# A change to a kernel

A Trainium2 kernel in Tile. Each change is traced through the code before it is run; then its result is given, and at the end why.

## The inputs

From the reference program:

~~~python
kernel_name = 'mk_xattn_ffn_d2_seqx_r4_1a9d7b'
~~~

The reference program's inputs, by name, type and shape:

~~~text
x: float32 [4, 512, 512]
ctx_1024: float32 [4, 512, 256]
L0_xattn_in_proj_w: float32 [512, 256]
L0_xattn_conv_w: float32 [512, 4]
L0_xattn_conv_b: float32 [512]
L0_xattn_x_proj_w: float32 [48, 512]
L0_xattn_dt_proj_w: float32 [512, 16]
L0_xattn_dt_proj_b: float32 [512]
L0_xattn_A_log: float32 [512, 16]
L0_xattn_D: float32 [512]
L0_ffn_gate_weight: float32 [64, 512]
L0_ffn_gate_up_proj: float32 [64, 384, 512]
L0_ffn_down_proj: float32 [64, 512, 192]
L0_ffn_similarity: float32 [64, 64]
L1_xattn_Wq: float32 [512, 2048]
L1_xattn_Wk: float32 [256, 2048]
L1_xattn_Wv: float32 [256, 2048]
L1_xattn_Wo: float32 [2048, 512]
L1_xattn_gq: float32 [128]
L1_xattn_gk: float32 [128]
L1_ffn_w1: float32 [2048, 512]
L1_ffn_w2: float32 [512, 2048]
~~~

## The kernel

This version passes the check below.

~~~python
from contextlib import ExitStack
import concourse.bass as bass
import concourse.tile as tile
from concourse import mybir
from concourse._compat import with_exitstack
from concourse.masks import make_identity
F32 = mybir.dt.float32
F16 = mybir.dt.float16
BF16 = mybir.dt.bfloat16
I32 = mybir.dt.int32
U32 = mybir.dt.uint32
AF = mybir.ActivationFunctionType
ALU = mybir.AluOpType
AX = mybir.AxisListType
PSUM = bass.MemoryType.PSUM
DRAM = bass.MemoryType.DRAM
P = 128
B, S, DM = 4, 512, 512
NT = B * S // P
NC = DM // P
CTX = 256
EPS = 1e-5
DS, DC, DR = 16, 4, 16
NG = 4
E, TOPK, SEL, FI = 64, 8, 4, 192
THRESH = 0.5
FH = FI // 2
NB = (B * S * TOPK + E * (P - 1)) // P
H, HD = 16, 128
HG = 4
DH = 2048
RESET = 1e30
MAGIC = 12582912.0
class Common:
    def __init__(self, tc, pool):
        nc = tc.nc
        self.tc, self.nc = tc, nc
        self.ident = pool.tile([P, P], F32, name="ident")
        make_identity(nc, self.ident)
        self.ones = pool.tile([P, P], F32, name="ones")
        nc.vector.memset(self.ones, 1.0)
def rsqrt(nc, pool, out, v, tag):
    shape = list(out.shape)
    r = pool.tile(shape, F32, name=f"rs_r_{tag}", tag=f"rs_r_{tag}")
    t = pool.tile(shape, F32, name=f"rs_t_{tag}", tag=f"rs_t_{tag}")
    nc.scalar.activation(t, v, AF.Sqrt)
    nc.vector.reciprocal(r, t)
    nc.vector.tensor_tensor(t, r, r, ALU.mult)
    nc.vector.tensor_tensor(t, t, v, ALU.mult)
    nc.vector.tensor_scalar(t, t, -0.5, 1.5, ALU.mult, ALU.add)
    nc.vector.tensor_tensor(out, r, t, ALU.mult)
def layernorm_stats(nc, pool, xs, tag):
    n = len(xs)
    mv = pool.tile([P, n, 2], F32, name=f"mv_{tag}", tag=f"mv_{tag}")
    for i, x in enumerate(xs):
        st = pool.tile([P, 6], F32, name=f"st_{tag}", tag=f"st_{tag}")
        nc.vector.bn_stats(st, x)
        nc.vector.bn_aggr(mv[:, i, :], st)
    ve = pool.tile([P, n], F32, name=f"ve_{tag}", tag=f"ve_{tag}")
    nc.vector.tensor_scalar(ve, mv[:, :, 1], EPS, None, ALU.add)
    rstd = pool.tile([P, n], F32, name=f"rstd_{tag}", tag=f"rstd_{tag}")
    rsqrt(nc, pool, rstd, ve, tag)
    return mv, rstd
@with_exitstack
def ssm_phase(ctx, cm, x_all, w):
    tc, nc = cm.tc, cm.nc
    pool = {n: ctx.enter_context(tc.tile_pool(name=f"a_p{n}", bufs=n)) for n in (1, 2, 3, 4, 5, 6)}
    cp = ctx.enter_context(tc.tile_pool(name="a_const", bufs=1))
    small = ctx.enter_context(tc.tile_pool(name="a_small", bufs=2))
    dp = ctx.enter_context(tc.tile_pool(name="a_dram", bufs=1, space=DRAM))
    ps = ctx.enter_context(tc.tile_pool(name="a_ps", bufs=1, space=PSUM))
    pda = ctx.enter_context(tc.tile_pool(name="a_pda", bufs=2, space=PSUM))
    KC = CTX // P
    NP = DS // 2
    R = 64
    wcv_dram = dp.tile([P, KC, DC, DM], F32, name="wcv_dram")
    winT = pool[4].tile([P, KC, DM], F32, name="winT", tag="bb")
    nc.scalar.dma_start(winT, w["in_proj_wT"].rearrange("(k p) e -> p k e", p=P))
    cw = pool[4].tile([P, DC, DM], F32, name="cw", tag="cb")
    nc.scalar.dma_start(cw, w["conv_wT"].unsqueeze(0).to_broadcast([P, DC, DM]))
    wcv = []
    for k, tag in enumerate(("bb", "cb")):
        t = pool[4].tile([P, DC, DM], F32, name=f"wcv{k}", tag=tag)
        nc.vector.tensor_tensor(t, winT[:, k:k + 1, :].to_broadcast([P, DC, DM]), cw, ALU.mult)
        wcv.append(t)
    vecs = {}
    for n in ("conv_b", "D"):
        t = vecs[n] = cp.tile([P, NC], F32, name=f"v_{n}")
        nc.scalar.dma_start(t, w[n])
    negA = cp.tile([P, NC, DS], F32, name="negA")
    nc.scalar.dma_start(negA, w["A_log"].rearrange("(c p) n -> p c n", p=P))
    xpT = cp.tile([P, NC, R], F32, name="xpT")
    nc.vector.memset(xpT[:, :, DR:R // 2], 0.0)
    for at, rows_ in ((slice(0, DR), slice(0, DR)), (slice(R // 2, R), slice(DR, DR + 2 * DS))):
        nc.scalar.dma_start(xpT[:, :, at],
                            w["x_proj_wT"][:, rows_].rearrange("(c p) k -> p c k", p=P))
    dtT = cp.tile([DR + 1, DM], F32, name="dtT")
    nc.scalar.dma_start(dtT[0:DR, :], w["dt_proj_wT"])
    nc.scalar.dma_start(dtT[DR:, :], w["dt_proj_b"])
    nc.scalar.activation(negA, negA, AF.Exp)
    nc.vector.tensor_scalar(negA, negA, -1.0, -1e-27, ALU.mult, ALU.min)
    half = cp.tile([P, NC], F32, name="half")
    nc.vector.memset(half, -0.5)
    bc_dram = dp.tile([B, R // 2, S], F32, name="bc_dram")
    st = {}
    def load_ctx(b):
        t = pool[2].tile([P, KC, S + DC - 1], F32, name="ctxb")
        nc.vector.memset(t[:, :, 0:DC - 1], 0.0)
        nc.sync.dma_start(t[:, :, DC - 1:],
                          w["ctxT"][:, b * S:(b + 1) * S].rearrange("(k p) s -> p k s", p=P))
        st[b] = dict(ctx=t, u=[], gz=[], delta=[], du=[], bb=[], cb=[],
                     mv=small.tile([P, NC, 2], F32, name="mv"))
    def load_wcv(b, c):
        t = pool[2].tile([P, KC, DC, P], F32, name="wcvc")
        nc.sync.dma_start(t, wcv_dram[:, :, :, c * P:(c + 1) * P])
        st[b]["w"] = lambda k, j: t[:, k, j, :]
    def conv(b, c, parts):
        s = st[b]
        if 0 in parts:
            s["pin"] = ps.tile([P, S], F32, name="pin")
        for i in parts:
            k, j = divmod(i, DC)
            nc.tensor.matmul(s["pin"], s["w"](k, j), s["ctx"][:, k, j:j + S], start=i == 0,
                             stop=i == KC * DC - 1)
    def take_conv(b, c):
        u = pool[6].tile([P, S], F32, name="u")
        nc.scalar.activation(u, st[b]["pin"], AF.Identity, bias=vecs["conv_b"][:, c:c + 1])
        st[b]["u"].append(u)
    def silu_u(b):
        for u in st[b]["u"]:
            nc.scalar.activation(u, u, AF.Silu)
    def stats(b, c):
        sts = small.tile([P, 6], F32, name="st_a")
        nc.vector.bn_stats(sts, x_all[:, b * NC + c, :])
        nc.vector.bn_aggr(st[b]["mv"][:, c, :], sts)
    def norm(b):
        s = st[b]
        ve = small.tile([P, NC], F32, name="ve_a")
        nc.gpsimd.tensor_scalar(ve, s["mv"][:, :, 1], EPS, None, ALU.add)
        s["rstd"] = small.tile([P, NC], F32, name="rstd_a")
        nc.gpsimd.tensor_tensor(s["rstd"], ve, half, ALU.pow)
        s["nmr"] = small.tile([P, NC], F32, name="nmr")
        nc.vector.scalar_tensor_tensor(s["nmr"], s["mv"][:, :, 0], -1.0, s["rstd"], ALU.mult,
                                       ALU.mult)
    def silu_gz(b):
        s = st[b]
        for c in range(NC):
            gz = pool[5].tile([P, S], F32, name="gz")
            nc.scalar.activation(gz, x_all[:, b * NC + c, :], AF.Silu, bias=s["nmr"][:, c:c + 1],
                                 scale=s["rstd"][:, c:c + 1])
            s["gz"].append(gz)
    def project(b):
        pd = st[b]["pd"] = ps.tile([R, S], F32, name="pd", tag="pa")
        for c in range(NC):
            nc.tensor.matmul(pd, xpT[:, c, :], st[b]["u"][c], start=c == 0, stop=c == NC - 1)
    def take_project(b):
        xd = st[b]["xd"] = pool[1].tile([R, S], F32, name="xd")
        nc.scalar.activation(xd, st[b]["pd"], AF.Identity, bias=cm.ident[0:R, DR:DR + 1])
        nc.sync.dma_start(bc_dram[b], xd[R // 2:, :])
    def rows(b, g):
        for name, row in (("bb", g * NG), ("cb", DS + g * NG)):
            t = pool[4].tile([P, NG, S], F32, name=name, tag=name)
            nc.sync.dma_start(
                t, bc_dram[b, row:row + NG, :].unsqueeze(0).to_broadcast([P, NG, S]))
            st[b][name].append(t)
    def steps_a(b, c):
        s = st[b]
        pdt = s["pdt"] = ps.tile([P, S], F32, name="pdt", tag="pa")
        nc.tensor.matmul(pdt, dtT[:, c * P:(c + 1) * P], s["xd"][0:DR + 1, :], start=True,
                         stop=True)
        e, wt, ln = (pool[1].tile([P, S], F32, name=n) for n in ("e", "wt", "ln"))
        s["e"], s["wt"], s["ln"] = e, wt, ln
        nc.scalar.activation(e, pdt, AF.Abs)
        nc.scalar.activation(e, e, AF.Exp, scale=-1.0)
        nc.scalar.activation(wt, e, AF.Identity, bias=cm.ones[:, 0:1])
        nc.scalar.activation(ln, wt, AF.Ln)
    def steps_b(b, c):
        s = st[b]
        e, wt, ln = s["e"], s["wt"], s["ln"]
        nc.vector.scalar_tensor_tensor(e, wt, 1.0, e, ALU.subtract, ALU.subtract)
        nc.vector.tensor_tensor(e, ln, e, ALU.subtract)
        delta = pool[5].tile([P, S], F32, name="delta")
        nc.vector.scalar_tensor_tensor(delta, s["pdt"], 0.0, e, ALU.max, ALU.add)
        du = pool[5].tile([P, S], F32, name="du")
        nc.gpsimd.tensor_tensor(du, delta, s["u"][c], ALU.mult)
        nc.gpsimd.memset(delta[:, 0:1], RESET)
        s["delta"].append(delta)
        s["du"].append(du)
    seq = [(b, c, i) for b in range(B) for c in range(NC) for i in range(NP)]
    dBus, dAs, hcs, yTs = {}, {}, {}, {}
    def inputs(q):
        if q < len(seq):
            b, c, i = seq[q]
            j = i % 2 * 2
            dBus[q] = pool[3].tile([P, 2, S], F32, name="dBu")
            nc.gpsimd.tensor_tensor(dBus[q], st[b]["bb"][i // 2][:, j:j + 2, :],
                                    st[b]["du"][c].unsqueeze(1).to_broadcast([P, 2, S]), ALU.mult)
    def decays(q):
        if q < len(seq):
            b, c, i = seq[q]
            dAs[q] = pda.tile([P, 2, S], F32, name="dA")
            for j in range(2):
                n = 2 * i + j
                nc.scalar.activation(dAs[q][:, j, :], st[b]["delta"][c], AF.Exp,
                                     scale=negA[:, c, n:n + 1])
    def scan(q):
        b, c, i = seq[q]
        j = i % 2 * 2
        cb = st[b]["cb"][i // 2][:, j:j + 2, :]
        hc = hcs[q] = pool[4].tile([P, 2, S], F32, name="hc")
        dA, dBu = dAs.pop(q), dBus.pop(q)
        on_pool = i % 2 == 0 and i < 6 + c % 2
        h = hc if on_pool else dA
        flat = [t.rearrange("p a s -> p (a s)") for t in (h, dA, dBu)]
        nc.vector.tensor_tensor_scan(*flat, 0.0, ALU.mult, ALU.add)
        (nc.gpsimd if on_pool else nc.vector).tensor_tensor(hc, h, cb, ALU.mult)
    def turn_onto(yT, t, first, last):
        for lc in range(NC):
            nc.tensor.matmul(yT[:, lc, :], t[:, lc * P:(lc + 1) * P], cm.ident,
                             is_transpose=True, start=first and lc == 0, stop=last,
                             skip_group_check=True)
    def sums(q):
        if q < 0:
            return
        b, c, i = seq[q]
        if i == 0:
            yTs[b, c] = ps.tile([P, NC, P], F32, name="yT")
        hc = hcs.pop(q)
        for j in range(2):
            turn_onto(yTs[b, c], hc[:, j, :], i == 0 and j == 0, i == NP - 1 and j == 1)
        if i == 4:
            turn_onto(yTs[b, c], st[b]["Du"], False, False)
    def gate(b, c):
        s = st[b]
        s["Du"] = pool[1].tile([P, S], F32, name="Du")
        nc.scalar.activation(s["Du"], s["u"][c], AF.Copy, scale=vecs["D"][:, c:c + 1])
        pg = ps.tile([P, NC, P], F32, name="pgz", tag="pa")
        for lc in range(NC):
            nc.tensor.transpose(pg[:, lc, :], s["gz"][c][:, lc * P:(lc + 1) * P], cm.ident)
        s["pgz"] = pg
    def take_gate(b, c):
        s = st[b]
        s["gzT"] = pool[1].tile([P, NC, P], F32, name="gzT")
        nc.scalar.copy(s["gzT"], s["pgz"])
    def result(b, c):
        t = pool[1].tile([P, NC, P], F32, name="yg")
        nc.vector.tensor_tensor(t, yTs.pop((b, c)), st[b]["gzT"], ALU.mult)
        xv = x_all[:, b * NC:(b + 1) * NC, c * P:(c + 1) * P]
        nc.gpsimd.tensor_tensor(xv, xv, t, ALU.add)
    def ahead(b, s):
        if s == 0:
            load_ctx(b)
            load_wcv(b, 0)
        if s % 4 == 0 and 4 <= s <= 16:
            take_conv(b, s // 4 - 1)
        if s < 16:
            conv(b, s // 4, (s % 4 * 2, s % 4 * 2 + 1))
            if s % 4 == 2 and s < 12:
                stw = st[b]["w"]
                load_wcv(b, s // 4 + 1)
                st[b]["w"], st[b]["w2"] = stw, st[b]["w"]
            if s % 4 == 3 and s < 12:
                st[b]["w"] = st[b]["w2"]
        if s in (12, 13, 14, 15):
            stats(b, s - 12)
        if s == 16:
            norm(b)
        if s == 17:
            silu_u(b)
        if s == 18:
            project(b)
        if s == 19:
            take_project(b)
        if s in (20, 22, 25, 27):
            steps_a(b, (20, 22, 25, 27).index(s))
        if s in (21, 23, 26, 28):
            steps_b(b, (21, 23, 26, 28).index(s))
        if s == 24:
            silu_gz(b)
        if s in (26, 28, 30, 31):
            rows(b, (26, 28, 30, 31).index(s))
    load_ctx(0)
    for c in range(NC):
        stats(0, c)
    norm(0)
    for c in range(NC):
        st[0]["w"] = lambda k, j: wcv[k][:, j, c * P:(c + 1) * P]
        conv(0, c, range(KC * DC))
        take_conv(0, c)
    for k in range(KC):
        nc.sync.dma_start(wcv_dram[:, k], wcv[k])
    silu_u(0)
    project(0)
    take_project(0)
    silu_gz(0)
    for g in range(DS // NG):
        rows(0, g)
    for c in range(NC):
        steps_a(0, c)
        steps_b(0, c)
        if c == 0:
            decays(0)
            inputs(0)
            inputs(1)
    SL = NC * NP
    for q, (b, c, i) in enumerate(seq):
        inputs(q + 2)
        decays(q + 1)
        if i == 1 and q > 1:
            result(*seq[q - 2][:2])
        scan(q)
        if b + 1 < B:
            ahead(b + 1, q % SL)
        if i == 2:
            gate(b, c)
        if i == 3:
            take_gate(b, c)
        sums(q - 1)
    sums(len(seq) - 1)
    result(B - 1, NC - 1)
def bmid(ap, n):
    return ap.unsqueeze(1).to_broadcast([ap.shape[0], n, ap.shape[1]])
@with_exitstack
def moe_phase(ctx, cm, x_all, w):
    tc, nc = cm.tc, cm.nc
    keep = ctx.enter_context(tc.tile_pool(name="b_keep", bufs=1))
    dp = ctx.enter_context(tc.tile_pool(name="b_dram", bufs=1, space=DRAM))
    xn_dram = dp.tile([B * S, DM], F32, name="xn_dram")
    y_dram = dp.tile([NB * P, DM], F32, name="y_dram")
    wk = keep.tile([P, NT, TOPK], F32, name="wk")
    pos = keep.tile([P, NT, TOPK], I32, name="pos")
    tok = keep.tile([P, NB], I32, name="tok")
    gidx = keep.tile([P, NB], I32, name="gidx")
    didx = keep.tile([P, NB], I32, name="didx")
    route(cm, x_all, w, xn_dram, wk, pos, tok, gidx, didx)
    experts(cm, w, xn_dram, y_dram, tok, gidx, didx)
    with tc.tile_pool(name="b_comb", bufs=8) as gp:
        for t in range(NT):
            for k in range(TOPK):
                yg = gp.tile([P, DM], F32, name="yg")
                nc.gpsimd.indirect_dma_start(
                    out=yg, out_offset=None, in_=y_dram[:, :],
                    in_offset=bass.IndirectOffsetOnAxis(ap=pos[:, t, k:k + 1], axis=0))
                nc.vector.scalar_tensor_tensor(x_all[:, t, :], yg, wk[:, t, k:k + 1],
                                               x_all[:, t, :], ALU.mult, ALU.add)
@with_exitstack
def route(ctx, cm, x_all, w, xn_dram, wk, pos, tok, gidx, didx):
    tc, nc = cm.tc, cm.nc
    cp = ctx.enter_context(tc.tile_pool(name="r_const", bufs=1))
    p2 = ctx.enter_context(tc.tile_pool(name="r_p2", bufs=2))
    p4 = ctx.enter_context(tc.tile_pool(name="r_p4", bufs=4))
    ps = ctx.enter_context(tc.tile_pool(name="r_ps", bufs=2, space=PSUM))
    p1 = ctx.enter_context(tc.tile_pool(name="r_p1", bufs=1, space=PSUM))
    vec, gp = nc.vector, nc.gpsimd
    gwT = cp.tile([P, NC, E], F32, name="gwT")
    nc.sync.dma_start(gwT, w["gate_wT"].rearrange("(c p) e -> p c e", p=P))
    sim = cp.tile([E, E], F32, name="sim")
    nc.sync.dma_start(sim, w["similarity"])
    def iota(shape, name, pattern, base=0, mult=0):
        t = cp.tile(shape, I32, name=f"{name}_i")
        gp.iota(t, pattern=pattern, base=base, channel_multiplier=mult)
        return t
    def as_float(t, name, dtype=F32):
        f = cp.tile(list(t.shape), dtype, name=name)
        vec.tensor_copy(f, t)
        return f
    iota_e = as_float(iota([P, E], "iota_e", [[1, E]]), "iota_e")
    iota_b = iota([P, NB], "iota_b", [[1, NB]])
    iota_b32, iota_b16 = as_float(iota_b, "iota_b32"), as_float(iota_b, "iota_b16", F16)
    iota_p16 = as_float(iota([P, P], "iota_p", [[1, P]]), "iota_p16", F16)
    tokf = as_float(iota([P, NT], "tokf", [[P, NT]], mult=1), "tokf")
    lane = as_float(iota([P, 1], "lane", [[0, 1]], mult=1), "lane")
    before = cp.tile([P, P], F32, name="before")
    upto = cp.tile([P, P], F32, name="upto")
    for t, op in ((before, ALU.is_gt), (upto, ALU.is_ge)):
        gp.affine_select(out=t, in_=cm.ones, pattern=[[1, P]], compare_op=op, fill=0.0, base=0,
                         channel_multiplier=-1)
    gp.affine_select(out=sim, in_=sim, pattern=[[1, E]], compare_op=ALU.not_equal, fill=1.0,
                     base=0, channel_multiplier=-1)
    mv, rstd = layernorm_stats(nc, cp, [x_all[:, t, :] for t in range(NT)], "b")
    top = cp.tile([P, NT, TOPK], F32, name="top")
    idx = cp.tile([P, NT, TOPK], U32, name="idx")
    for t in range(NT):
        xn = p2.tile([P, DM], F32, name="xn")
        vec.tensor_scalar(xn, x_all[:, t, :], mv[:, t, 0:1], rstd[:, t:t + 1],
                          ALU.subtract, ALU.mult)
        nc.sync.dma_start(xn_dram[t * P:(t + 1) * P, :], xn)
        pt = ps.tile([P, NC, P], F32, name="pt")
        for c in range(NC):
            nc.tensor.transpose(pt[:, c, :], xn[:, c * P:(c + 1) * P], cm.ident)
        xT = p2.tile([P, NC, P], F32, name="xT")
        nc.scalar.copy(xT, pt)
        pl = ps.tile([P, E], F32, name="pl")
        for c in range(NC):
            nc.tensor.matmul(pl, xT[:, c, :], gwT[:, c, :], start=c == 0, stop=c == NC - 1)
        nmx = p4.tile([P, 1], F32, name="nmx")
        vec.tensor_reduce(nmx, pl, AX.X, ALU.max, negate=True)
        probs = p4.tile([P, E], F32, name="probs")
        tot = p4.tile([P, 1], F32, name="tot")
        nc.scalar.activation(probs, pl, AF.Exp, bias=nmx, accum_out=tot)
        vec.reciprocal(tot, tot)
        vec.tensor_scalar(probs, probs, tot, None, ALU.mult)
        vec.max(top[:, t, :], probs)
        vec.max_index(idx[:, t, :], top[:, t, :], probs)
    ssum = cp.tile([P, NT], F32, name="ssum")
    vec.tensor_reduce(ssum, top, AX.X, ALU.add)
    vec.tensor_scalar(ssum, ssum, 1e-12, None, ALU.max)
    vec.reciprocal(ssum, ssum)
    vec.tensor_tensor(wk, top, ssum.unsqueeze(2).to_broadcast([P, NT, TOPK]), ALU.mult)
    idxf = as_float(idx, "idxf")
    def onehot(k, name="oh"):
        oh = p4.tile([P, NT, E], F32, name=name)
        vec.tensor_tensor(oh, idxf[:, :, k:k + 1].to_broadcast([P, NT, E]), bmid(iota_e, NT),
                          ALU.is_equal)
        return oh
    def over_tiles(cnt, name):
        s = cp.tile([P, E], F32, name=name)
        vec.tensor_reduce(s, cnt.rearrange("p t e -> p e t"), AX.X, ALU.add)
        return s
    def small_psum(shape):
        return p1.tile(shape, F32, name="psmall", tag="psmall")
    def column(lhsT, rhs, name, n):
        pp = small_psum([n, 1])
        nc.tensor.matmul(pp, lhsT, rhs, start=True, stop=True)
        s = cp.tile([n, 1], F32, name=name)
        vec.tensor_copy(s, pp)
        return s
    sums = []
    for name, k0, k1 in (("prim", 0, SEL), ("sec", SEL, TOPK)):
        cnt = cp.tile([P, NT, E], F32, name=f"cnt_{name}")
        for k in range(k0, k1):
            oh = onehot(k)
            if k == k0:
                vec.tensor_copy(cnt, oh)
            else:
                vec.tensor_tensor(cnt, cnt, oh, ALU.add)
        sums.append(over_tiles(cnt, f"sum_{name}"))
        if name == "prim":
            cnt_all = cnt
    prim_c = column(sums[0], cm.ones[:, 0:1], "prim_c", E)
    sec_c = column(sums[1], cm.ones[:, 0:1], "sec_c", E)
    prow = small_psum([E, E])
    nc.tensor.matmul(prow, cm.ones[:, 0:E], sums[0], start=True, stop=True)
    pm = cp.tile([E, E], F32, name="pm")
    vec.tensor_scalar(pm, prow, 0.5, None, ALU.is_ge)
    cand = cp.tile([E, E], F32, name="cand")
    vec.tensor_tensor(cand, sim, pm, ALU.mult)
    vec.tensor_scalar(pm, pm, 1.0, 3e38, ALU.subtract, ALU.mult)
    vec.tensor_tensor(cand, cand, pm, ALU.add)
    best = cp.tile([E, 8], F32, name="best")
    besti = cp.tile([E, 8], U32, name="besti")
    vec.max(best, cand)
    vec.max_index(besti, best, cand)
    bestf = as_float(besti, "bestf")
    rep = cp.tile([E, 1], F32, name="rep")
    mapc = cp.tile([E, 1], F32, name="mapc")
    vec.tensor_scalar(rep, best[:, 0:1], THRESH, None, ALU.is_ge)
    vec.tensor_scalar(mapc, sec_c, 0.5, None, ALU.is_ge)
    vec.tensor_tensor(rep, rep, mapc, ALU.mult)
    vec.tensor_scalar(mapc, prim_c, 0.5, None, ALU.is_lt)
    vec.tensor_tensor(rep, rep, mapc, ALU.mult)
    vec.tensor_tensor(mapc, bestf[:, 0:1], lane[0:E, :], ALU.subtract)
    vec.tensor_tensor(mapc, mapc, rep, ALU.mult)
    vec.tensor_tensor(mapc, mapc, lane[0:E, :], ALU.add)
    dmap = cp.tile([E, E], F32, name="dmap")
    vec.tensor_scalar(dmap, cm.ident[0:E, 0:E], mapc, None, ALU.mult)
    pmap = small_psum([P, E])
    nc.tensor.matmul(pmap, cm.ones[0:E, :], dmap, start=True, stop=True)
    maprow = cp.tile([P, E], F32, name="maprow")
    vec.tensor_copy(maprow, pmap)
    for k in range(SEL, TOPK):
        oh = onehot(k)
        vec.tensor_tensor(oh, oh, bmid(maprow, NT), ALU.mult)
        vec.tensor_reduce(idxf[:, :, k:k + 1], oh, AX.X, ALU.add)
    for k in range(SEL, TOPK):
        vec.tensor_tensor(cnt_all, cnt_all, onehot(k), ALU.add)
    run = cp.tile([P, NT + 1, E], F32, name="run")
    vec.memset(run[:, 0, :], 0.0)
    for t in range(NT):
        vec.tensor_tensor(run[:, t + 1, :], run[:, t, :], cnt_all[:, t, :], ALU.add)
    count = column(run[:, NT, :], cm.ones[:, 0:1], "count", E)
    nblk = cp.tile([E, 1], F32, name="nblk")
    vec.tensor_scalar(nblk, count, 63.5, 1.0 / P, ALU.add, ALU.mult)
    vec.tensor_scalar(nblk, nblk, MAGIC, MAGIC, ALU.add, ALU.subtract)
    bend = column(upto[0:E, 0:E], nblk, "bend", E)
    start = cp.tile([E, E], F32, name="start")
    vec.tensor_scalar(start, before[0:E, 0:E], nblk, float(P), ALU.mult, ALU.mult)
    prank = [p1.tile([P, NT // 2, E], F32, name=f"prank{h}") for h in range(2)]
    for t in range(NT):
        out = prank[t // (NT // 2)][:, t % (NT // 2), :]
        nc.tensor.matmul(out, before, cnt_all[:, t, :], start=True, stop=False)
        nc.tensor.matmul(out, cm.ones, run[:, t, :], start=False, stop=False)
        nc.tensor.matmul(out, cm.ones[0:E, :], start, start=False, stop=True)
    row = cp.tile([P, NT, E], F32, name="row")
    for h in range(2):
        nc.scalar.copy(row[:, h * (NT // 2):(h + 1) * (NT // 2), :], prank[h])
    posf = cp.tile([P, NT, TOPK], F32, name="posf")
    for k in range(TOPK):
        oh = onehot(k)
        sel = p4.tile([P, NT, E], F32, name="sel")
        vec.tensor_tensor(sel, oh, row, ALU.mult)
        vec.tensor_reduce(posf[:, :, k:k + 1], sel, AX.X, ALU.add)
        if k + 1 < TOPK:
            vec.tensor_tensor(row, row, oh, ALU.add)
    vec.tensor_copy(pos, posf)
    parts = []
    for name, op, by in (("blk", ALU.arith_shift_right, 7), ("lin", ALU.bitwise_and, P - 1)):
        ti = cp.tile([P, NT, TOPK], I32, name=f"{name}_i")
        vec.tensor_scalar(ti, pos, by, None, op)
        parts.append(as_float(ti, f"{name}f"))
    blkf, linf = parts
    ptok = p1.tile([P, NB], F32, name="ptok", tag="psmall")
    for t in range(NT):
        for k in range(TOPK):
            ob = p4.tile([P, NB], F16, name="ob")
            vec.tensor_scalar(ob, iota_b16, blkf[:, t, k:k + 1], None, ALU.is_equal)
            ol = p4.tile([P, P], F16, name="ol")
            vec.tensor_scalar(ol, iota_p16, linf[:, t, k:k + 1], tokf[:, t:t + 1],
                              ALU.is_equal, ALU.mult)
            nc.tensor.matmul(ptok, ol, ob, start=t == 0 and k == 0,
                             stop=t == NT - 1 and k == TOPK - 1)
    vec.tensor_copy(tok, ptok)
    done = cp.tile([E, NB], F32, name="done")
    vec.tensor_scalar(done, iota_b32[0:E, :], bend, None, ALU.is_ge)
    pe = p1.tile([P, NB], F32, name="pe", tag="psmall")
    nc.tensor.matmul(pe, cm.ones[0:E, :], done, start=True, stop=True)
    ex = cp.tile([P, NB], F32, name="ex")
    vec.tensor_scalar(ex, pe, float(E - 1), None, ALU.min)
    rows = cp.tile([P, NB], F32, name="rows")
    for out, n in ((gidx, P), (didx, FH)):
        vec.tensor_scalar(rows, ex, float(n), lane, ALU.mult, ALU.add)
        vec.tensor_copy(out, rows)
@with_exitstack
def experts(ctx, cm, w, xn_dram, y_dram, tok, gidx, didx):
    tc, nc = cm.tc, cm.nc
    wp = ctx.enter_context(tc.tile_pool(name="e_w", bufs=5))
    sp = ctx.enter_context(tc.tile_pool(name="e_s", bufs=3))
    ps = ctx.enter_context(tc.tile_pool(name="e_ps", bufs=2, space=PSUM))
    def gather(name, n, width, table, index):
        t = wp.tile([n, width], F32, name=name)
        nc.gpsimd.indirect_dma_start(out=t, out_offset=None, in_=table,
                                     in_offset=bass.IndirectOffsetOnAxis(ap=index, axis=0))
        return t
    st = {}
    def load(i):
        xg = gather("xg", P, DM, xn_dram[:, :], tok[:, i:i + 1])
        wg = gather("wg", P, NC * 2 * FI, w["gate_up"], gidx[:, i:i + 1])
        wd = gather("wd", FH, 2 * DM, w["down"], didx[0:FH, i:i + 1])
        st[i] = dict(xg=xg, wg=wg.rearrange("p (c f) -> p c f", c=NC),
                     wd=wd.rearrange("p (j h) -> p j h", j=2))
    def turn_x(i):
        s = st[i]
        pt = ps.tile([P, NC, P], F32, name="pt")
        for c in range(NC):
            nc.tensor.transpose(pt[:, c, :], s["xg"][:, c * P:(c + 1) * P], cm.ident)
        s["xT"] = sp.tile([P, NC, P], F32, name="xT")
        nc.scalar.copy(s["xT"], pt)
    def gate_up(i):
        s = st[i]
        pg = ps.tile([P, 2 * FI], F32, name="pg")
        for c in range(NC):
            nc.tensor.matmul(pg, s["xT"][:, c, :], s["wg"][:, c, :], start=c == 0,
                             stop=c == NC - 1)
        sg = sp.tile([P, FI], F32, name="sg")
        nc.scalar.activation(sg, pg[:, 0:FI], AF.Silu)
        s["h"] = sp.tile([P, FI], F32, name="h")
        nc.vector.tensor_tensor(s["h"], sg, pg[:, FI:], ALU.mult)
    def turn_h(i):
        s = st[i]
        pt = ps.tile([FH, 2, P], F32, name="pht")
        for j in range(2):
            nc.tensor.transpose(pt[:, j, :], s["h"][:, j * FH:(j + 1) * FH], cm.ident)
        s["hT"] = sp.tile([FH, 2, P], F32, name="hT")
        nc.vector.tensor_copy(s["hT"], pt)
    def down(i):
        s = st.pop(i)
        po = ps.tile([P, DM], F32, name="po")
        for j in range(2):
            nc.tensor.matmul(po, s["hT"][:, j, :], s["wd"][:, j, :], start=j == 0, stop=j == 1)
        yo = sp.tile([P, DM], F32, name="yo")
        nc.vector.tensor_copy(yo, po)
        nc.sync.dma_start(y_dram[i * P:(i + 1) * P, :], yo)
    for i in range(NB + 2):
        if i < NB:
            load(i)
            turn_x(i)
        if i >= 2:
            turn_h(i - 2)
        if 1 <= i <= NB:
            gate_up(i - 1)
        if i >= 2:
            down(i - 2)
@with_exitstack
def attn_phase(ctx, cm, x_all, w):
    tc, nc = cm.tc, cm.nc
    cp = ctx.enter_context(tc.tile_pool(name="c_const", bufs=1))
    p1 = ctx.enter_context(tc.tile_pool(name="c_p1", bufs=1))
    p2 = ctx.enter_context(tc.tile_pool(name="c_p2", bufs=2))
    p3 = ctx.enter_context(tc.tile_pool(name="c_p3", bufs=3))
    small = ctx.enter_context(tc.tile_pool(name="c_small", bufs=4))
    pmm = ctx.enter_context(tc.tile_pool(name="c_pmm", bufs=2, space=PSUM))
    psc = ctx.enter_context(tc.tile_pool(name="c_psc", bufs=2, space=PSUM))
    ptr = ctx.enter_context(tc.tile_pool(name="c_ptr", bufs=2, space=PSUM))
    pav = ctx.enter_context(tc.tile_pool(name="c_pav", bufs=1, space=PSUM))
    W4 = HG * HD
    KC = CTX // P
    ctxT = cp.tile([P, KC, B, S], F32, name="ctxT")
    nc.sync.dma_start(ctxT.rearrange("p k b s -> p k (b s)"),
                      w["ctxT"].rearrange("(k p) s -> p k s", p=P))
    gains = cp.tile([HD, 2], F32, name="gains")
    nc.sync.dma_start(gains[:, 0:1], w["gq"])
    nc.sync.dma_start(gains[:, 1:2], w["gk"])
    gkq = cp.tile([HD, 1], F32, name="gkq")
    nc.vector.tensor_scalar(gkq, gains[:, 0:1], gains[:, 1:2], HD ** -0.5, ALU.mult, ALU.mult)
    mv, rstd = layernorm_stats(nc, cp, [x_all[:, t, :] for t in range(NT)], "c")
    xnT = cp.tile([P, NC, B * S], F32, name="xnT")
    for t in range(NT):
        xn = p2.tile([P, DM], F32, name="xn", tag="kn")
        nc.vector.tensor_scalar(xn, x_all[:, t, :], mv[:, t, 0:1], rstd[:, t:t + 1],
                                ALU.subtract, ALU.mult)
        pt = ptr.tile([P, NC, P], F32, name="pt")
        for c in range(NC):
            nc.tensor.transpose(pt[:, c, :], xn[:, c * P:(c + 1) * P], cm.ident)
        nc.scalar.copy(xnT[:, :, t * P:(t + 1) * P], pt)
    def keys_values(b, wt):
        kT = p2.tile([HD, HG, S], F32, name="kT")
        v = p2.tile([P, S // P, W4], F32, name="v")
        for kc in range(S // P):
            at = slice(kc * P, (kc + 1) * P)
            pk = pmm.tile([P, W4], F32, name="pk", tag="pmm")
            for c in range(KC):
                nc.tensor.matmul(pk, ctxT[:, c, b, at], wt["Wk"][:, c, :], start=c == 0,
                                 stop=c == KC - 1)
            kn = p2.tile([P, HG, HD], F32, name="kn")
            nc.scalar.copy(kn.rearrange("p h d -> p (h d)"), pk)
            sq = p2.tile([P, HG, HD], F32, name="ksq", tag="sq")
            nc.gpsimd.tensor_tensor(sq, kn, kn, ALU.mult)
            ms = small.tile([P, HG], F32, name="kms")
            nc.vector.tensor_reduce(ms, sq, AX.X, ALU.add)
            nc.vector.tensor_scalar(ms, ms, 1.0 / HD, EPS, ALU.mult, ALU.add)
            rk = small.tile([P, HG], F32, name="rk")
            rsqrt(nc, small, rk, ms, "k")
            nc.vector.tensor_tensor(kn, kn, rk.unsqueeze(2).to_broadcast([P, HG, HD]), ALU.mult)
            pt = ptr.tile([P, HG, P], F32, name="pkt", tag="pt")
            for h in range(HG):
                nc.tensor.transpose(pt[:, h, :], kn[:, h, :], cm.ident)
            nc.vector.tensor_scalar(kT[:, :, kc * P:(kc + 1) * P], pt, gkq, None, ALU.mult)
            pv = pmm.tile([P, W4], F32, name="pv", tag="pmm")
            for c in range(KC):
                nc.tensor.matmul(pv, ctxT[:, c, b, at], wt["Wv"][:, c, :], start=c == 0,
                                 stop=c == KC - 1)
            nc.scalar.copy(v[:, kc, :], pv)
        return kT, v
    def queries(b, h, wt):
        pq = pmm.tile([HD, S], F32, name="pq", tag="pmm")
        for c in range(NC):
            nc.tensor.matmul(pq, wt["Wq"][:, c, h * HD:(h + 1) * HD],
                             xnT[:, c, b * S:(b + 1) * S], start=c == 0, stop=c == NC - 1)
        qT = p2.tile([HD, S], F32, name="qT")
        nc.scalar.copy(qT, pq)
        sq = p2.tile([HD, S], F32, name="qsq", tag="sq")
        nc.gpsimd.tensor_tensor(sq, qT, qT, ALU.mult)
        pss = pav.tile([P, S // P], F32, name="pss")
        for i in range(S // P):
            nc.tensor.matmul(pss[:, i:i + 1], sq[:, i * P:(i + 1) * P], cm.ones[:, 0:1],
                             start=True, stop=True)
        ms = small.tile([P, S // P], F32, name="qms")
        nc.vector.tensor_scalar(ms, pss, 1.0 / HD, EPS, ALU.mult, ALU.add)
        rq = small.tile([P, S // P], F32, name="rq")
        rsqrt(nc, small, rq, ms, "q")
        return qT, rq
    def scores(kT, h, qT, rq, i):
        pscore = psc.tile([P, S], F32, name="psc")
        nc.tensor.matmul(pscore, qT[:, i * P:(i + 1) * P], kT[:, h, :], start=True, stop=True)
        mx = small.tile([P, 1], F32, name="mx")
        nc.vector.tensor_reduce(mx, pscore, AX.X, ALU.max, negate=True)
        nc.vector.tensor_tensor(mx, mx, rq[:, i:i + 1], ALU.mult)
        e = p3.tile([P, S], F32, name="e")
        tot = small.tile([P, 1], F32, name="tot")
        nc.scalar.activation(e, pscore, AF.Exp, bias=mx, scale=rq[:, i:i + 1], accum_out=tot)
        nc.vector.reciprocal(tot, tot)
        nc.vector.tensor_scalar(e, e, tot, None, ALU.mult)
        return e
    def turn(e, eT, i):
        pt = ptr.tile([P, S // P, P], F32, name="pet", tag="pt")
        for kc in range(S // P):
            nc.tensor.transpose(pt[:, kc, :], e[:, kc * P:(kc + 1) * P], cm.ident)
        (nc.vector.tensor_copy if i % 2 else nc.scalar.copy)(eT[:, :, i * P:(i + 1) * P], pt)
    def values(eT, v, h, oT):
        po = pav.tile([HD, S], F32, name="po")
        for kc in range(S // P):
            nc.tensor.matmul(po, v[:, kc, h * HD:(h + 1) * HD], eT[:, kc, :], start=kc == 0,
                             stop=kc == S // P - 1)
        nc.scalar.copy(oT[:, h, :], po)
    def project(b, oT, wt):
        for i in range(S // P):
            px = pmm.tile([P, DM], F32, name="px", tag="pmm")
            for h in range(HG):
                nc.tensor.matmul(px, oT[:, h, i * P:(i + 1) * P], wt["Wo"][:, h, :],
                                 start=h == 0, stop=h == HG - 1)
            xv = x_all[:, b * NC + i, :]
            nc.vector.tensor_tensor(xv, xv, px, ALU.add)
    def load(g):
        cols = slice(g * W4, (g + 1) * W4)
        wt = {}
        for n, kk, pool in (("Wk", KC, p1), ("Wv", KC, p1), ("Wq", NC, p2)):
            wt[n] = pool.tile([P, kk, W4], F32, name=n)
            nc.sync.dma_start(wt[n], w[n][:, cols].rearrange("(c p) e -> p c e", p=P))
        wt["Wo"] = p1.tile([P, HG, DM], F32, name="Wo")
        nc.sync.dma_start(wt["Wo"], w["Wo"][cols, :].rearrange("(h p) e -> p h e", p=P))
        return wt
    tail = None
    for g in range(H // HG):
        wt = load(g)
        for b in range(B):
            kT, v = keys_values(b, wt)
            oT = p2.tile([HD, HG, S], F32, name="oT")
            for h in range(HG):
                qT, rq = queries(b, h, wt)
                eT = p2.tile([P, S // P, S], F32, name="eT")
                es = [scores(kT, h, qT, rq, 0)]
                if tail is not None:
                    tail()
                for i in range(S // P):
                    if i + 1 < S // P:
                        es.append(scores(kT, h, qT, rq, i + 1))
                    turn(es[i], eT, i)
                def tail(eT=eT, v=v, h=h, oT=oT, b=b, wt=wt):
                    values(eT, v, h, oT)
                    if h == HG - 1:
                        project(b, oT, wt)
    tail()
def quantize(nc, pool, out, x, scale, lo, hi, name, on_act=False):
    t = pool.tile(list(x.shape), F32, name=f"q_{name}")
    nc.vector.tensor_scalar(t, x, scale, hi, ALU.mult, ALU.min)
    nc.vector.tensor_scalar(t, t, lo, MAGIC, ALU.max, ALU.add)
    if on_act:
        nc.scalar.activation(out, t, AF.Copy, bias=-MAGIC)
    else:
        nc.gpsimd.tensor_scalar(out, t, -MAGIC, 1.0, ALU.add, ALU.mult)
@with_exitstack
def ffn_phase(ctx, cm, x_all, out, w):
    tc, nc = cm.tc, cm.nc
    cp = ctx.enter_context(tc.tile_pool(name="d_const", bufs=1))
    psum = ctx.enter_context(tc.tile_pool(name="d_ps", bufs=2, space=PSUM))
    ptr = ctx.enter_context(tc.tile_pool(name="d_ptr", bufs=1, space=PSUM))
    NH = DH // P
    w1 = cp.tile([P, NC, DH], BF16, name="w1")
    w2 = cp.tile([P, NH, DM], BF16, name="w2")
    wmean = []
    with tc.tile_pool(name="d_load", bufs=1) as lp, tc.tile_pool(name="d_q", bufs=2) as qp:
        srcs = []
        for n, kk in (("w1T", NC), ("w2T", NH)):
            t = lp.tile([P, NC, DH], F32, name=f"{n}_f")
            nc.sync.dma_start(t.rearrange("p a b -> p (a b)").rearrange("p (k o) -> p k o", k=kk),
                              w[n].rearrange("(k p) o -> p k o", p=P))
            srcs.append(t)
        for t, dst, n in zip(srcs, (w1, w2), ("1", "2")):
            part = lp.tile([P, NC], F32, name=f"part{n}")
            for c in range(NC):
                nc.vector.tensor_reduce(part[:, c:c + 1], t[:, c, :], AX.X, ALU.add,
                                        apply_absolute_value=True)
            one = lp.tile([P, 1], F32, name=f"one{n}")
            nc.vector.tensor_reduce(one, part, AX.X, ALU.add)
            pm = psum.tile([P, 1], F32, name="pm", tag="ph")
            nc.tensor.matmul(pm, cm.ones, one, start=True, stop=True)
            m = cp.tile([P, 1], F32, name=f"wmean{n}")
            nc.vector.tensor_scalar(m, pm, 1.0 / (DM * DH), EPS, ALU.mult, ALU.max)
            wmean.append(m)
            ws = lp.tile([P, 1], F32, name=f"ws{n}")
            nc.vector.reciprocal(ws, m)
            d = dst.rearrange("p a b -> p (a b)").rearrange("p (c e) -> p c e", c=NC)
            for c in range(NC):
                quantize(nc, qp, d[:, c, :], t[:, c, :], ws, -1.0, 1.0, "w", on_act=True)
    p2 = ctx.enter_context(tc.tile_pool(name="d_p2", bufs=2))
    small = ctx.enter_context(tc.tile_pool(name="d_small", bufs=4))
    identb = cp.tile([P, P], BF16, name="identb")
    nc.vector.tensor_copy(identb, cm.ident)
    mv, rstd = layernorm_stats(nc, cp, [x_all[:, t, :] for t in range(NT)], "d")
    def scales(x, wm, name):
        mx = small.tile([P, 1], F32, name=f"mx{name}")
        nc.vector.tensor_reduce(mx, x, AX.X, ALU.max, apply_absolute_value=True)
        nc.vector.tensor_scalar(mx, mx, EPS, None, ALU.max)
        sc = small.tile([P, 1], F32, name=f"sc{name}")
        nc.vector.reciprocal(sc, mx)
        nc.vector.tensor_scalar(sc, sc, 127.0, None, ALU.mult)
        de = small.tile([P, 1], F32, name=f"de{name}")
        nc.vector.tensor_scalar(de, mx, 1.0 / 127.0, wm, ALU.mult, ALU.mult)
        return sc, de
    def turn(q, n, name):
        qT = p2.tile([P, n, P], BF16, name=f"T{name}")
        for s in range(0, n, 8):
            m = min(8, n - s)
            pt = ptr.tile([P, m, P], BF16, name=f"pt{name}{s}")
            for c in range(m):
                nc.tensor.transpose(pt[:, c, :], q[:, (s + c) * P:(s + c + 1) * P], identb)
            nc.vector.tensor_copy(qT[:, s:s + m, :], pt)
        return qT
    def first(t):
        xn = p2.tile([P, DM], F32, name="xn")
        nc.vector.tensor_scalar(xn, x_all[:, t, :], mv[:, t, 0:1], rstd[:, t:t + 1],
                                ALU.subtract, ALU.mult)
        sc, de = scales(xn, wmean[0], "a")
        xq = p2.tile([P, DM], BF16, name="xq")
        quantize(nc, p2, xq, xn, sc, -128.0, 127.0, "x")
        xT = turn(xq, NC, "x")
        hid = p2.tile([P, DH], F32, name="hid")
        for n in range(DH // 512):
            ph = psum.tile([P, 512], F32, name="ph")
            for c in range(NC):
                nc.tensor.matmul(ph, xT[:, c, :], w1[:, c, n * 512:(n + 1) * 512],
                                 start=c == 0, stop=c == NC - 1)
            nc.scalar.activation(hid[:, n * 512:(n + 1) * 512], ph, AF.Gelu, scale=de)
        return hid
    def second(t, hid):
        sc, de = scales(hid, wmean[1], "b")
        hq = p2.tile([P, DH], BF16, name="hq")
        quantize(nc, p2, hq, hid, sc, -128.0, 127.0, "h")
        hT = turn(hq, NH, "h")
        po = psum.tile([P, DM], F32, name="po")
        for c in range(NH):
            nc.tensor.matmul(po, hT[:, c, :], w2[:, c, :], start=c == 0, stop=c == NH - 1)
        y = p2.tile([P, DM], F32, name="y")
        nc.vector.scalar_tensor_tensor(y, po, de, x_all[:, t, :], ALU.mult, ALU.add)
        nc.sync.dma_start(out[t * P:(t + 1) * P, :], y)
    hid = first(0)
    for t in range(NT):
        now = hid
        if t + 1 < NT:
            hid = first(t + 1)
        second(t, now)
@with_exitstack
def whole(ctx, tc, io):
    nc = tc.nc
    keep = ctx.enter_context(tc.tile_pool(name="keep", bufs=1))
    x_all = keep.tile([P, NT, DM], F32, name="x_all")
    for b in range(B):
        cols = slice(b * S, (b + 1) * S)
        nc.sync.dma_start(x_all[:, b * NC:(b + 1) * NC, :],
                          io["x"][cols, :].rearrange("(c p) d -> p c d", p=P))
    cm = Common(tc, keep)
    ssm_phase(cm, x_all, io)
    moe_phase(cm, x_all, io)
    attn_phase(cm, x_all, io)
    ffn_phase(cm, x_all, io["out"], io)
def kernel(**inputs):
    import numpy as np
    import concourse.bacc as bacc
    from concourse.bass_utils import run_bass_kernel_spmd
    def get(name):
        return np.asarray(inputs[name])
    def per_part(name):
        return get(name).reshape(-1, P).T
    a, f, c, d = "L0_xattn_", "L0_ffn_", "L1_xattn_", "L1_ffn_"
    arrays = {
        "x": get("x").reshape(B * S, DM),
        "ctxT": get("ctx_1024").reshape(B * S, CTX).T,
        "in_proj_wT": get(a + "in_proj_w").T,
        "conv_wT": get(a + "conv_w").T,
        "conv_b": per_part(a + "conv_b"),
        "x_proj_wT": get(a + "x_proj_w").T,
        "dt_proj_wT": get(a + "dt_proj_w").T,
        "dt_proj_b": get(a + "dt_proj_b").reshape(1, DM),
        "A_log": get(a + "A_log"),
        "D": per_part(a + "D"),
        "gate_wT": get(f + "gate_weight").T,
        "gate_up": get(f + "gate_up_proj").reshape(E, 2 * FI, NC, P).transpose(0, 3, 2, 1)
        .reshape(E * P, NC * 2 * FI),
        "down": get(f + "down_proj").reshape(E, DM, 2, FH).transpose(0, 3, 2, 1)
        .reshape(E * FH, 2 * DM),
        "similarity": get(f + "similarity"),
        "Wq": get(c + "Wq"),
        "Wk": get(c + "Wk"),
        "Wv": get(c + "Wv"),
        "Wo": get(c + "Wo"),
        "gq": get(c + "gq").reshape(HD, 1),
        "gk": get(c + "gk").reshape(HD, 1),
        "w1T": get(d + "w1").T,
        "w2T": get(d + "w2").T,
    }
    arrays = {n: np.ascontiguousarray(v) for n, v in arrays.items()}
    nc = bacc.Bacc("TRN2", target_bir_lowering=False, num_devices=1)
    io = {n: nc.dram_tensor(n, v.shape, mybir.dt.from_np(v.dtype), kind="ExternalInput").ap()
          for n, v in arrays.items()}
    io["out"] = nc.dram_tensor("out", (B * S, DM), F32, kind="ExternalOutput").ap()
    with tile.TileContext(nc) as tc:
        whole(tc, io)
    r = run_bass_kernel_spmd(nc, [arrays], core_ids=[0])
    return r.results[0]["out"].reshape(B, S, DM)
~~~

## The check

Each version is built for the chip and then run in the instruction-level simulator with its race detector on. The run must end, and the outputs must be finite and agree with the reference within bounds. A version can fail by a data race, a semaphore race, a deadlock, NaN or inf, wrong values, a read of memory that it has not written, or a refusal by the build. The simulator fills memory that was never written with NaN and refuses most reads of bytes that still belong to an earlier tile. Tile gives a tile its slot at its first write; tiles of one tag take their slots in the order in which the code first writes them, while other ready work may be reordered; a deadlock over slots is found when the kernel is built.

## Change 1, to the kernel above

~~~diff
--- before.py
+++ after.py
@@ -839,7 +839,8 @@
         nc.sync.dma_start(x_all[:, b * NC:(b + 1) * NC, :],
                           io["x"][cols, :].rearrange("(c p) d -> p c d", p=P))
     cm = Common(tc, keep)
-    ssm_phase(cm, x_all, io)
+    with tc.manual_schedule():
+        ssm_phase(cm, x_all, io)
     moe_phase(cm, x_all, io)
     attn_phase(cm, x_all, io)
     ffn_phase(cm, x_all, io["out"], io)
~~~

### Trace

1. The diff has one hunk, in `whole`: `ssm_phase(cm, x_all, io)` moves inside `with tc.manual_schedule():`. No shape, index, dtype, tag or operand changes. Every pool opened in `ssm_phase` is touched through ordering only, among them SBUF `pool[1..6]`, `small`, and PSUM `ps` (bufs 1: `pin`, `yT`, shared tag `pa`) and `pda` (bufs 2). The other three phases stay outside the block.

2. What can the block alter? The printed lines do not define `manual_schedule`. By its name, the instructions keep the order in which the code writes them, instead of being reordered as they become ready. Data reads are safe in written order, since each value is produced before it is used. What remains is slots: a tile's first write needs every access to the slot's old tile to be able to finish without it.

3. Tags `bb` and `cb`, 4 slots each. The order is `winT`/`cw`, `wcv0`/`wcv1`, then four row tiles for b=0. The `wcv_dram` writes precede `rows(0, g)`, so the third and fourth row tiles find the first two slots finished. For b=1, `rows` runs at s=26, 28, 30, 31. `cb[0]` is last read by `scan(25)`, `cb[1]` by `scan(27)`, `cb[2]` by `scan(29)`, and `cb[3]` by `scan(31)`, which stands before `ahead(b + 1, q % SL)`. These close.

4. `u`, 6 slots: b=1 writes at s=4, 8, 12, 16. The third reuses u(0,0), last read in `gate` at q=2; the fourth reuses u(0,1), read at q=10. `delta`, 5 slots: the write at s=28 reuses delta(0,2), whose last decay is `decays(23)`, issued at q=22. `gz`, 5 slots: at s=24 the fourth tile reuses gz(0,2), read at q=18. All have finished readers.

5. Rings inside the loop. `inputs(q + 2)` with 3 `dBu` slots needs `scan(q-1)`, already written. `decays(q + 1)` with 2 `dA` slots needs `scan(q-1)`. `hc` has 4 slots and needs `sums(q-4)`, issued at q-3. `yT`: `result` at i=1 comes before `sums(q-1)` with its i=0 opening. `pin`: `take_conv` precedes the next `conv` at s=4, 8, 12. No cycle here.

6. Tag `pa`, one slot, holds `pd`, `pdt` and `pgz`. Before the loop: `project`, `take_project`, then each `steps_a` followed by `steps_b`, which is orderly. In the loop `gate` writes `pgz` at s=2, 10, 18, 26 and `take_gate` reads it at s=3, 11, 19, 27, both after `ahead`.

7. s=18: `ahead` runs `project(1)`, writing `pd`; then `gate(0,2)` must write `pgz` into the same slot, while `take_project` comes only at s=19. Is this a cycle? A builder that places all instructions in one list would stop at that transpose. With per-engine queues, TensorE waits while ScalarE passes `decays(20)` and reaches `take_project`. `decays(20)` needs only `scan(18)`, so `pd` is freed. This case depends on how strict the order is.

8. s=26: `steps_b(1,2)` reads `pdt` inside `ahead`, then `gate(0,3)` writes `pgz`. Fine.

9. s=27: `ahead` runs `steps_a(1,3)`: `nc.tensor.matmul(pdt, ...)` with tag `pa`, then `nc.scalar.activation(e, pdt, AF.Abs)`. Only afterwards comes `take_gate(0,3)`: `nc.scalar.copy(s["gzT"], s["pgz"])`. The matmul needs the slot of `pgz`, freed only by that copy. The copy is behind the Abs on ScalarE, and the Abs needs the matmul. The Trainium skill's PSUM page states that ScalarE queues are strict FIFO, so the copy cannot overtake. The cycle is matmul, `pgz` release, copy, Abs, matmul, and it closes even with separate queues per engine.

10. Why could the unchanged kernel pass? The copy of `pgz` is ready once the gate transposes finish and `result(0,2)` has read the old `gzT`, so a scheduler free to reorder puts it before the blocked Abs. First-write order in `pa` stays `pgz`, then `pdt`. The block removes exactly that freedom.

11. Races and values: tracked dependencies are not removed by any printed line, no arithmetic changes and no space is added. Nothing else precedes the slot cycle.

12. Weighing: under written order the `pa` slot blocks at s=18 for one global list, or at s=27 in any case. It should appear as a slot deadlock during the build. The remaining doubt is the exact meaning of `manual_schedule`.

Verdict before the run: it deadlocks (chance of passing: 7 in 100).

### Result

The version deadlocked.

~~~text
DeadlockException: Deadlock detected!
Tile pdt_943 (needed by I-944, InstMatmult from kernel.py::169) is waiting for a slot of tag 'pa' of pool 'a_ps' (bufs=1); all of that tag's slots are held by pgz_922.
Tile cb_1019 (needed by I-1020, InstDMACopy from kernel.py::163) is waiting for a slot of tag 'cb' (without tag= or offset=, a tile's tag is its name) of pool 'a_p4' (bufs=4); all of that tag's slots are held by cb_229, cb_233, cb_918, cb_979.
If the tiles on a line above must be live at the same time, raise bufs= for their tag or give some of them another tag.
  line 887, in kernel: with tile.TileContext(nc) as tc:
~~~

## Trying a fix

Step 9 found this fault: `pdt_943`, written by I-944 at s=27, waits for the only `pa` slot, held by `pgz_922`, while `take_gate` stands behind the Abs. `cb_1019`, the s=30 row tile, only waits behind the stalled scans. The `pgz` write and copy need a gap in `pa` use.

~~~diff
--- before.py
+++ after.py
@@ -310,10 +310,9 @@
             result(*seq[q - 2][:2])
         scan(q)
+        if i == 1:
+            gate(b, c)
+            take_gate(b, c)
         if b + 1 < B:
             ahead(b + 1, q % SL)
-        if i == 2:
-            gate(b, c)
-        if i == 3:
-            take_gate(b, c)
         sums(q - 1)
     sums(len(seq) - 1)
~~~

The gate pair now runs at s=1, 9, 17 and 25 before `ahead`. The `pd` interval is 18 to 19, and the `pdt` intervals are 20-21, 22-23, 25-26 and 27-28, so no `pa` tile spans the pair. `result` reads the old `gzT` first; the old `Du` is last read at i=5. Counts of `gz` and `u` slots stay sufficient and no space is added. A hidden cycle in another ring remains the main risk. Chance of passing: 87 in 100.

The patched version passed the check.

The pass confirms that moving the gate pair to i=1 before `ahead` removes the `pa` cycle; the patched version was not run on a chip. It cures the fault and keeps all of `ssm_phase` in the block. It gives up the trip between the transposes and the `gzT` copy, in which ScalarE had other work. The same move also ends the wait on `pd` at s=18, but no run tested that alone.

## Why change 1 failed

The deciding rule is that inside `manual_schedule()` each engine keeps written order, so a copy that frees a slot cannot pass an earlier instruction on its engine that depends on the slot's next tile. The message and the name support the rule; no printed line defines it. In the passing kernel, the scheduler was likely free to place the ready copy before the blocked Abs.

On a chip. The build stops while the instructions are being ordered, so no program exists and nothing reaches a chip.

The trace in hindsight. The verdict of a deadlock was right, and step 9 decided it. Step 7 left s=18 open. The result settles it: ordering passed `pd` and stopped at the fourth `pdt` of b=1, so engines are ordered separately and not as one list. Step 2 rested on a guess from the name `manual_schedule`, which the message bears out. Step 10's account of the passing kernel stays likely, since its schedule is not printed. The counts of steps 3 to 5, that the other rings hold no cycle, agree with the patched version's pass.

To carry over. When a block that was reordered freely is put under written order, walk each tag of n slots, in SBUF and PSUM, trip by trip, and, where its tiles finish in the order of their first writes, pair each tile's last reader with the first write of the tile n places later. The reader may be written after that write if it is on another engine, as `take_project` is at s=18. It must not stand behind an instruction on its own engine that depends on that write, and what it needs must not stand behind that write or depend on it, through any engine.
